# Attention with position bias plus a top-two mixture-of-experts feed-forward layer

A Trainium2 kernel in raw Bass, and a series of changes to it. Each change is traced through the code, then its result is given.

The kernel runs 32 sequences of 256 rows through attention with 16 heads and a per-head position bias, then sends every row to two of eight experts. Each engine walks the sequences in order, and at sequence `HALF` = 18 all of them work through 71 expert blocks of 256 rows. Position biases pass through `gst`, are stored to the DRAM buffer `skew` by `write_unit`, and come back shifted into `extra` by `read_unit`; five of the eight units of a sequence are made one sequence ahead. Expert weights and rows are staged in DRAM (`w1_d`, `w2_d`, `x_place`, `y_place`) and moved by the sync and Pool queues. Explicit semaphores order everything, with DMAs counting in steps of 16.

## The inputs

The reference program's inputs, by name, type and shape:

~~~text
L0_attn_X: float32 [32, 256, 128]
L0_attn_Wq: float32 [128, 1024]
L0_attn_bq: float32 [1024]
L0_attn_Wk: float32 [128, 1024]
L0_attn_Wv: float32 [128, 1024]
L0_attn_Wproj: float32 [1024, 128]
L0_attn_bproj: float32 [128]
L0_attn_Wr: float32 [128, 160]
L0_attn_br: float32 [160]
L0_attn_b_nd: float32 [10, 128]
L0_ffn_router_w: float32 [8, 128]
L0_ffn_w1: float32 [8, 512, 128]
L0_ffn_b1: float32 [8, 512]
L0_ffn_w2: float32 [8, 128, 512]
L0_ffn_b2: float32 [8, 128]
~~~

## The kernel

This version passes the check below. Parts that the changes do not touch are left out, as marked.

~~~python
from contextlib import ExitStack
import concourse.bass as bass
from concourse import mybir
ALU = mybir.AluOpType
ACT = mybir.ActivationFunctionType
AX_X = mybir.AxisListType.X
F32 = mybir.dt.float32
F32R = mybir.dt.float32r
U32 = mybir.dt.uint32
I32 = mybir.dt.int32
P = 128
BANK = 512
NEG = -1.0e9
BIG = 3.0e38
EPS = 1e-5
def at(start, size):
    return slice(start, start + size) if isinstance(start, int) else bass.ds(start, size)
def here(i, h, heads, start):
    return heads if h >= 0 else i > start
def wait_from(engine, semaphore, value):
    if value > 0:
        engine.wait_ge(semaphore, value)
def build(nc, X, Wq, bq, Wk, Wv, Wproj, bproj, Wr, br, b_nd, router_w, w1, b1, w2, b2, out):
    B, T, E = X.shape
    NB, WIN = b_nd.shape
    H = Wr.shape[1] // NB
    DQ = Wq.shape[1] // H
    NX, FF, _ = w1.shape
    TILES = B * T // P
    PAIRS = H // 2
    QUADS = H // 4
    FC = FF // P
    BLOCKS = B * T // BANK
    PER = BANK // P
    TOP = 2
    ROWS = BANK // 2
    RT = ROWS // P
    STEPS = B * T // ROWS
    PLACES = (TOP * B * T - NX) // ROWS + NX
    SURE = TOP * B * T // ROWS
    HALF = B // 2 + 2
    GROUPS = H // PER
    RS = 3 * PER * NB
    RP = 2 * PER * NB
    SCALE = 1.0 / float(DQ) ** 0.5
    PB = 8
    LB = 4
    ROWS_AHEAD = 4
    WEIGHTS = 3
    XR = 2
    assert E == P and WIN == P and T == 2 * P and 2 * DQ == P and FC == 4 and NX == 8 and H == 16 and B == 32
    ctx = ExitStack()
    with ctx:
        top = [((nc.sbuf_base + 31) // 32) * 32]
        def sb(name, shape, dt=F32):
            size = 4
            for n in shape[1:]:
                size *= n
            t = nc.alloc_sbuf_tensor_at(name, shape, dt, offset=top[0])
            top[0] += (size + 31) // 32 * 32
            return t
        def sem(name):
            return ctx.enter_context(nc.semaphore(name))
# ... lines 64 to 142 left out
        top[0] = yget_at
        w_raw = sb("w_raw", [P, 2, FF])
        lgT_at = top[0]
        w_turned = sb("w_turned", [P, 2, FF])
        assert top[0] <= weights_at
        top[0] = lgT_at
        lgT = sb("lgT", [P, BANK])
        top[0] = weights_at + 4 * 2 * ROW2
        w2t = sb("w2t", [P, NX, FF])
        assert top[0] <= nc.sbuf_usable_end
        top[0] = weights_at
# ... lines 154 to 157 left out
        bproj_bc = sb("bproj_bc", [P, E])
        b1T = sb("b1T", [P, NX * FC])
        rank = sb("rank", [P, NX])
        numi = sb("numi", [P, PLACES], I32)
        assert top[0] <= weights_at + 4 * 2 * ROW2
        lg2 = sb("lg2", [P, TILES, NX])
        one2 = sb("one2", [P, TILES, NX])
# ... lines 165 to 206 left out
        rw_r = sb("rw_r", [NX, E])
        b1_r = sb("b1_r", [NX * FC, P])
        b_r = sb("b_r", [NB, WIN])
        brev = sb("brev", [NB, WIN])
# ... lines 211 to 218 left out
        ps = ctx.enter_context(nc.psum_tensor("ps", [P, 8, BANK], F32))
        ROW = 2 * P
        skew = nc.dram_tensor("skew", [2 * H * P * ROW], F32)
        x_place = nc.dram_tensor("x_place", [PLACES * ROWS + ROWS, E], F32)
        y_place = nc.dram_tensor("y_place", [PLACES * ROWS, E], F32)
        w1_d = nc.dram_tensor("w1_d", [NX, P, RAW1], F32)
        w2_d = nc.dram_tensor("w2_d", [NX, P, ROW2], F32)
        def skew_rows(tile, head, count, first, size, pitch):
            return bass.AP(skew, (tile * H + head) * P * ROW + first,
                           [[pitch, P], [P * ROW, count], [1, size]])
# ... lines 229 to 262 left out
        w2_psum = sem("w2_psum")
        w2_made = sem("w2_made")
        w2_put = sem("w2_put")
        lg_made = sem("lg_made")
        bproj_added = sem("bproj_added")
# ... lines 268 to 272 left out
        counts_taken = sem("counts_taken")
        biases_put = sem("biases_put")
        zeroed = sem("zeroed")
        w_in = [sem(f"w_in{n}") for n in range(2)]
# ... lines 277 to 332 left out
        H_BANK, Y_BANK, XB_BANK = (0, 1, 2, 3), (4, 5), (7, 6)
        S_BANK, PT_BANK, KEY_BANK, HEAD_BANK, MISC_BANK = ((0, 1), (2, 3)), 4, 5, 6, 7
        Q_MEAN_BANK, K_MEAN_BANK, V_MEAN_BANK, WR_MEAN_BANK = (0, 1), (2, 3), (0, 1), 7
        UNITS = [(0, 0, "v", 0, 0, 0), (0, 1, "g", 2, 1, 0), (0, 2, "r", 0, 0, 1), (0, 3, "g", 3, 0, 0),
                 (1, 0, "v", 0, 1, 0), (1, 1, "g", 3, 1, 0),
                 (2, 0, "v", 1, 0, 0), (2, 1, "g", 0, 0, 1), (2, 3, "g", 0, 1, 1),
                 (3, 0, "v", 1, 1, 0), (3, 1, "g", 1, 0, 1), (3, 2, "g", 1, 1, 1), (3, 3, "g", 2, 0, 1)]
        START = [(kind, k, t, 0) for _, _, kind, k, t, ahead in UNITS if ahead]
        POSITIONS_OWN = [(g, t) for _, _, kind, g, t, ahead in UNITS if kind == "g" and not ahead]
        POSITIONS_DVE = [(g, t) for _, place, kind, g, t, _ in UNITS if kind == "g" and place == 1]
        POSITIONS_AHEAD = [(g, t) for _, _, kind, g, t, ahead in UNITS if kind == "g" and ahead]
        LAG = 2
        COUNT_AT = 2
        TURN_AT = {4 * i + d: 2 * i + (d == 2) for i in range(NX // 2) for d in (1, 2)}
        ALL, UNIT_AT, TURN_UNIT = list(START), {}, []
        for i in range(B):
            for d, place_at, kind, k, t, ahead in UNITS:
                if ahead and i + 1 == B:
                    continue
                UNIT_AT.setdefault((4 * i + d, place_at), []).append(len(ALL))
                ALL.append((kind, k, t, i + ahead))
                if (d, place_at) == (1, 1) and i == COUNT_AT:
                    UNIT_AT[4 * i + d, 2] = [len(ALL)]
                    ALL.append(("c", 0, 0, i))
                if (d, place_at) in ((1, 1), (2, 1)) and 4 * i + d in TURN_AT:
                    UNIT_AT[4 * i + d, 4 - d] = [len(ALL)]
                    TURN_UNIT.append(len(ALL))
                    ALL.append(("w", TURN_AT[4 * i + d], 0, i))
        DS = 4 * B
        MOVES = (2, 3, 3, 2)
        def moves_from(q):
            at_q = [q + n for n in range(DS - q) for _ in range(MOVES[(q + n) % QUADS])]
            return at_q[:TILES * TOP]
        spread_at, fetch_at = moves_from(4 * 4 + 1), moves_from(4 * HALF + 1)
        assert spread_at[-1] < 4 * HALF - 3 and fetch_at[-1] < DS - 3
        rows_at = [spread_at[4 * j] for j in range(TILES // 2)]
        block_at = [fetch_at[8 * n + 7] for n in range(BLOCKS)]
        def add_at(n, later):
            own = QUADS * (2 * n + 2) + 1 if n + 1 < BLOCKS else 0
            return max(block_at[n] + 1 + later, own)
        def moves_at(table, q):
            return [m for m, at_q in enumerate(table) if at_q == q]
        def unit_taken(engine, n):
            kind, k, t, seq = ALL[n]
            if kind == "v":
                engine.wait_ge(val_made, 4 * seq + (2 * k + t + 1))
            elif kind == "r":
                engine.wait_ge(r_copied, seq + 1)
            elif kind == "g":
                engine.wait_ge(g_made[2 * k + t], seq + 1)
            elif kind == "w":
                engine.wait_ge(w_made, k + 1)
            else:
                engine.wait_ge(counts_taken, 1)
        block = ctx.enter_context(nc.Block())
        @block.sync
        def _(sp):
            x_v = X.rearrange("b (u p) e -> p (b u) e", p=P)
            def load_x(q):
                sp.dma_start(acc[:, 16 * q:16 * q + 16, :], x_v[:, 16 * q:16 * q + 16, :]).then_inc(x_in[q], 16)
            sp.dma_start(rw_r[:, :], router_w).then_inc(small_in, 16)
            sp.dma_start(b_r[:, :], b_nd).then_inc(small_in, 16)
            sp.dma_start(b1_r[:, :], b1.rearrange("e (c f) -> (e c) f", c=FC)).then_inc(small_in, 16)
            load_x(0)
            sp.dma_start(br_row[:, :], br.partition_broadcast(1)).then_inc(wr_in, 16)
            sp.dma_start(wr_r[:, :], Wr).then_inc(wr_in, 16)
            load_x(1)
            sp.dma_start(bq_row[:, :], bq.partition_broadcast(1)).then_inc(wq_in, 16)
            sp.dma_start(wqk_r[:, 0, :], Wq).then_inc(wq_in, 16)
            load_x(2)
# ... lines 403 to 406 left out
            sp.dma_start(skew_rows(0, 0, H, P, P, ROW),
                         fill[:, :].unsqueeze(1).broadcast_to([P, H, P])).then_inc(filled, 16)
            def write_unit(i, g, t):
                sp.wait_ge(g_made[2 * g + t], i + 1)
                wait_from(sp, skew_in[2 * g + t], i * 16)
                src = gst[:, 2 * (g % 2) + t, :].rearrange("p (h j) -> p h j", h=PER)
                sp.dma_start(skew_rows(t, PER * g, PER, 0, P, ROW), src).then_inc(skew_out[t], 16)
                if t == 1:
                    sp.dma_start(skew_rows(t, PER * g, PER, P, P, ROW), src).then_inc(skew_out[t], 16)
            def read_unit(i, g, t):
                sp.wait_ge(skew_out[t], (i * GROUPS + g + 1) * 16 * (t + 1))
                wait_from(sp, logit_made, i * PAIRS + 2 * (g + 1) - PAIRS)
                dst, src = extra[:, PER * g:PER * g + PER, t * P:(t + 1) * P], skew_rows(t, PER * g, PER, P - 1, P, ROW - 1)
                sp.dma_start(dst, src).then_inc(skew_in[2 * g + t], 16)
            def positions(i, units):
                for n, (g, t) in enumerate(units):
                    write_unit(i, g, t)
                    if n > 0:
                        read_unit(i, *units[n - 1])
                read_unit(i, *units[-1])
            def spread_weights(seq):
                par = seq % 2
                sp.wait_ge(r_low, seq + 1)
                for u in range(2 * GROUPS):
                    wait_from(sp, g_made[u], seq - 1)
                for s, part in enumerate((r_hi, r_hi, r_lo)):
                    for a in range(2):
                        sp.dma_start(rT[par][s * PER * NB:(s + 1) * PER * NB, :, a, :].bitcast(F32),
                                     part[a * PER * NB:(a + 1) * PER * NB, :].bitcast(F32).rearrange("p (k q) -> p k q", q=T)
                                     ).then_inc(r_in[par], 16)
            out_v = out.rearrange("b (u p) e -> p (b u) e", p=P)
            def store(n):
                sp.wait_ge(added, 2 * TOP * (n + 1))
                sp.wait_ge(attn_added, QUADS * (2 * n + 2))
                sp.dma_start(out_v[:, PER * n:PER * n + PER, :], acc[:, PER * n:PER * n + PER, :]).then_inc(out_done, 16)
            zeros = zero[:, :].unsqueeze(1).broadcast_to([P, RT, E])
            zero_v = x_place[:, :].rearrange("(n p r) e -> n p r e", p=P, r=RT)
            def zero_block(n):
                sp.dma_start(zero_v[n, :, :, :], zeros).then_inc(zeroed, 16)
            def zero_pads(experts_of):
                sp.wait_ge(owner_made, 1)
                for e in experts_of:
                    row = sp.value_load(pad_row[0:1, e:e + 1], min_val=0, max_val=PLACES * ROWS)
                    sp.dma_start(x_place[bass.ds(row, ROWS), :].rearrange("(p r) e -> p r e", r=RT), zeros).then_inc(zeroed, 16)
            def fetch_rows(n):
                wait_from(sp, spread[n % XR], n // XR * 128)
                sp.dma_start(xrow[:, n % XR, :, :], x_v[:, PER * n:PER * n + PER, :]).then_inc(xrow_in[n % XR], 16)
            def load_turn(e):
                if e >= 2:
                    sp.wait_ge(misc_psum, TURN_UNIT[e - 2] + 1)
                sp.dma_start(w_raw[:, e % 2, :].rearrange("f (c h) -> f c h", c=FC),
                             w1[e, :, :].rearrange("(c f) h -> f c h", c=FC)).then_inc(w_in[e % 2], 16)
            def store_turn(e):
                sp.wait_ge(w_made, e + 1)
                sp.dma_start(w1_d[e, :, 0:FF], w_turned[:, e % 2, :]).then_inc(w_out[e % 2], 16)
            def others(q):
                if q - 1 in TURN_AT:
                    store_turn(TURN_AT[q - 1])
                    if TURN_AT[q - 1] + 2 < NX:
                        load_turn(TURN_AT[q - 1] + 2)
                for n in range(SURE, PLACES):
                    if (n - SURE) // 2 == q:
                        zero_block(n)
                if 13 <= q < 17:
                    zero_pads(range(2 * (q - 13), 2 * (q - 12)))
                for n in range(BLOCKS):
                    if rows_at[2 * n] - 2 == q:
                        fetch_rows(n)
                    if block_at[n] + 4 == q:
                        store(n)
            def sequence(i, more=True):
                others(4 * i)
                write_unit(i, *POSITIONS_OWN[0])
                write_unit(i, *POSITIONS_OWN[1])
                if more:
                    spread_weights(i + 1)
                read_unit(i, *POSITIONS_OWN[0])
                read_unit(i, *POSITIONS_OWN[1])
                others(4 * i + 1)
                if i == HALF - 1:
                    first_rows(1)
                positions(i, POSITIONS_OWN[2:])
                others(4 * i + 2)
                if i == HALF - 1:
                    first_rows(2)
                if more:
                    positions(i + 1, POSITIONS_AHEAD[:2])
                    others(4 * i + 3)
                    if i == HALF - 1:
                        first_rows(3)
                    positions(i + 1, POSITIONS_AHEAD[2:])
                else:
                    others(4 * i + 3)
            spread_weights(0)
            sp.dma_start(w2_raw[:, :, :], w2.rearrange("e h f -> h e f")).then_inc(w2_in, 16)
            sp.dma_start(wproj[:, :, :], Wproj.rearrange("(k d) e -> d k e", d=P)).then_inc(proj_in, 16)
            sp.dma_start(bproj_bc[:, :], bproj.partition_broadcast(P)).then_inc(bproj_in, 16)
            sp.wait_ge(filled, 16)
            write_unit(0, *POSITIONS_AHEAD[0])
            sp.wait_ge(w2_psum, NX)
            read_unit(0, *POSITIONS_AHEAD[0])
            positions(0, POSITIONS_AHEAD[1:])
            sp.wait_ge(w2_made, NX)
            sp.dma_start(w2_d[:, :, 0:FF].rearrange("e p c -> p e c"), w2t[:, :, :]).then_inc(w2_put, 16)
            load_turn(0)
            load_turn(1)
            sp.wait_ge(small_made, 3)
            sp.dma_start(w1_d[:, :, FF:RAW1].rearrange("e p c -> p e c"),
                         b1T[:, :].rearrange("p (e c) -> p e c", c=FC)).then_inc(biases_put, 16)
            sp.dma_start(w2_d[:, :, FF:ROW2].rearrange("e p c -> p e c"), b2.partition_broadcast(P)).then_inc(biases_put, 16)
            sp.wait_ge(zero_made, 1)
            expert = {}
            def first_weights(b):
                g = b % WEIGHTS
                wait_from(sp, w1_low, b - WEIGHTS + 1)
                e = expert[b] = sp.value_load(owner[0:1, b:b + 1], min_val=0, max_val=NX - 1)
                sp.dma_start(w1raw[:, g, :], w1_d[bass.ds(e, 1), :, :].rearrange("a p c -> p (a c)")
                             ).then_inc(w1raw_in[g], 16)
            def second_weights(b):
                g = b % WEIGHTS
                wait_from(sp, y_made, b - WEIGHTS + 1)
                sp.dma_start(w2b[:, g, :], w2_d[bass.ds(expert[b], 1), :, :].rearrange("a p c -> p (a c)")
                             ).then_inc(w2b_in[g], 16)
            xp_v = x_place[:, :].rearrange("(u p) e -> p u e", p=P)
            yp_v = y_place[:, :].rearrange("(u p) e -> p u e", p=P)
            def block_rows(b, v):
                wait_from(sp, xb_psum, b - (ROWS_AHEAD - 1))
                sp.dma_start(placed[:, v, 0:RT, :], xp_v[:, RT * b:RT * b + RT, :]).then_inc(rows_in[v], 16)
            def block_out(b, u):
                sp.wait_ge(y_made, b + 1)
                sp.dma_start(yp_v[:, RT * b:RT * b + RT, :], yrow[:, u, :, :]).then_inc(y_out[u], 16)
            def experts(b, u, v):
                if b + WEIGHTS < PLACES:
                    first_weights(b + WEIGHTS)
                if b + 3 < PLACES:
                    block_rows(b + 3, (v + 3) % ROWS_AHEAD)
                if b + 1 < PLACES:
                    second_weights(b + 1)
                if b > 0:
                    block_out(b - 1, 1 - u)
            def first_rows(d):
                if d == 1:
                    for u in range(2):
                        sp.wait_ge(w_out[u], NX // 2 * 16)
                    sp.wait_ge(biases_put, 32)
                    sp.wait_ge(w2_put, 16)
                    for n in range(XR):
                        sp.wait_ge(spread[n], TILES * TOP // XR * 16)
                    first_weights(0)
                    block_rows(0, 0)
                elif d == 2:
                    first_weights(1)
                    block_rows(1, 1)
                else:
                    second_weights(0)
                    first_weights(2)
                    block_rows(2, 2)
            for i in range(HALF):
                sequence(i)
            for b in range(PLACES):
                experts(b, b % 2, b % ROWS_AHEAD)
            block_out(PLACES - 1, (PLACES - 1) % 2)
            for i in range(HALF, B):
                sequence(i, i + 1 < B)
            for n in range(BLOCKS):
                if block_at[n] + 4 >= DS:
                    store(n)
            sp.wait_ge(out_done, 16 * BLOCKS)
        XN_DVE = (5, 6, 8, 9, 11, 12, 14, 15)
        def xn_ready(engine, k):
            dve_blocks = sum(1 for b in XN_DVE if b <= k)
            if k in XN_DVE:
                engine.wait_ge(xn_dve, dve_blocks)
            else:
                engine.wait_ge(xn_pool, k + 1 - dve_blocks)
        @block.gpsimd
        def _(pool):
# ... lines 584 to 640 left out
            def round_weights(seq):
                pool.wait_ge(r_copied, seq + 1)
                if seq > 0:
                    pool.wait_ge(r_in[(seq - 1) % 2], (seq + 1) // 2 * 96)
                nc.gpsimd.tensor_copy(r_hi[:, :], r_raw[:, :]).then_inc(r_high, 1)
                pool.wait_ge(r_high, seq + 1)
                nc.gpsimd.tensor_tensor(r_lo[:, :], r_raw[:, :], r_hi[:, :].bitcast(F32), ALU.subtract).then_inc(r_low, 1)
# ... lines 648 to 665 left out
            def add_bias(k):
                if k == 0:
                    pool.wait_ge(bproj_in, 16)
                x = acc[:, PER * k:PER * k + PER, :]
                nc.gpsimd.tensor_tensor(x, x, bproj_bc[:, :].unsqueeze(1).broadcast_to([P, PER, E]),
                                        ALU.add).then_inc(bproj_added, 1)
            table_x = x_place[:, :]
            table_y = y_place[:, :]
            def spread_row(m):
                n, tile, k = m // (PER * TOP), m // TOP, m % TOP
                if m == 0:
                    pool.wait_ge(route, 2)
                    pool.wait_ge(zeroed, (PLACES - SURE + NX) * 16)
                if m % 4 == 0:
                    pool.wait_ge(xrow_made, m // 4 + 1)
# ... lines 681 to 699 left out
            def moves(q):
                for m in moves_at(spread_at, q):
                    spread_row(m)
                for m in moves_at(fetch_at, q):
                    fetch_row(m)
            def sequence(i, par, start, heads=True, more=True):
                for d in range(QUADS if heads else LAG):
                    if d == 0 and heads and more:
                        wait_from(pool, s_psum, i * PAIRS)
# ... lines 709 to 719 left out
            def split_weights(b, u):
                g = b % WEIGHTS
                pool.wait_ge(w1raw_in[g], 16 * (b // WEIGHTS + 1))
                wait_from(pool, hid_made, (b - 1) * FC)
                nc.gpsimd.tensor_copy(b1b[:, u, :], w1raw[:, g, FF:RAW1])
                nc.gpsimd.tensor_copy(w1b[:, u, 0:FF], w1raw[:, g, 0:FF]).then_inc(w1_high, 1)
                pool.wait_ge(w1_high, b + 1)
                nc.gpsimd.tensor_tensor(w1b[:, u, FF:2 * FF], w1raw[:, g, 0:FF], w1b[:, u, 0:FF].bitcast(F32),
                                        ALU.subtract).then_inc(w1_low, 1)
            for i in range(B):
                if i == HALF:
                    for b in range(PLACES):
                        split_weights(b, b % 2)
# ... lines 733 to 735 left out
        def _(act):
            for n, (dst, rows, cols) in enumerate(((rwT, P, NX), (bT, P, NB), (b1T, P, NX * FC))):
                act.wait_ge(small_psum, n + 1)
                if n == 0:
# ... lines 740 to 743 left out
            def deviations(n, first_tile, last_tile):
                act.wait_ge(var_ready, n + 1)
                nc.scalar.activation(std[:, first_tile:last_tile], var[:, first_tile:last_tile], ACT.Sqrt).then_inc(std_ready, 1)
            def turned(k):
                act.wait_ge(xnT_psum, k + 1)
                nc.scalar.copy(xnT[:, k * BANK:(k + 1) * BANK], ps[:, XT_BANK[k % 2], :]).then_inc(xnT_made, 1)
            def turned_logits(j):
                act.wait_ge(lgT_psum, j + 1)
                wait_from(act, lg_psum, j)
                nc.scalar.copy(lgT[:, :], ps[:, LGT_BANK, :]).then_inc(lgT_made, 1)
            def turned_w2(e):
                act.wait_ge(w2_psum, e + 1)
                nc.scalar.copy(w2t[:, e, :], ps[:, W2_BANK[e % 2], :]).then_inc(w2_made, 1)
            def high_weights(w, scale):
                act.wait_ge(qk_centred, 2 * w + 2)
                nc.scalar.activation(wqk_hi[:, w, :], wqk_r[:, w, :], ACT.Copy, scale=scale).then_inc(qk_high, 1)
            def values(count, seq, half, tile):
                act.wait_ge(misc_psum, count + 1)
                wait_from(act, head_psum, (seq - 1) * QUADS + (half + 1) * QUADS // 2)
                nc.scalar.copy(val[:, tile, half * BANK:(half + 1) * BANK], ps[:, MISC_BANK, :]).then_inc(val_made, 1)
            def weights(count, seq):
                act.wait_ge(misc_psum, count + 1)
                wait_from(act, r_low, seq)
                nc.scalar.copy(r_raw[:, :], ps[0:RP, MISC_BANK, :]).then_inc(r_copied, 1)
            def positions(count, seq, g, t):
                act.wait_ge(misc_psum, count + 1)
                wait_from(act, skew_out[t], (seq * GROUPS + g - 1) * 16 * (t + 1))
                nc.scalar.copy(gst[:, 2 * (g % 2) + t, :], ps[:, MISC_BANK, :]).then_inc(g_made[2 * g + t], 1)
            def turned_weights(count, j):
                act.wait_ge(misc_psum, count + 1)
                wait_from(act, w_out[j % 2], j // 2 * 16)
                nc.scalar.copy(w_turned[:, j % 2, :], ps[:, MISC_BANK, :]).then_inc(w_made, 1)
            def unit(n):
# ... lines 777 to 783 left out
                elif kind == "g" and (n < len(START) or (k, t) not in POSITIONS_DVE):
                    positions(n, seq, k, t)
            def keys(i, pair):
                act.wait_ge(key_psum, i * PAIRS + pair + 1)
                wait_from(act, s_psum, i * PAIRS + pair - 1)
                nc.scalar.copy(qk[:, pair % 2, :, :].rearrange("p n k -> p (n k)"),
                               ps[:, KEY_BANK, :]).then_inc(key_made, 1)
            def exponentials(i, pair, t):
                cols = slice(t * P, (t + 1) * P)
                act.wait_ge(logit0_made if t == 0 else logit_made, i * PAIRS + pair + 1)
                if t == 0:
                    wait_from(act, pT_psum, i * PAIRS + pair + 1 - PB // 2)
# ... lines 796 to 801 left out
            def heads_out(i, quad):
                act.wait_ge(head_psum, i * QUADS + (quad + 1))
                wait_from(act, out_psum, i * QUADS + quad)
                nc.scalar.copy(headT[:, :, :].rearrange("p n t -> p (n t)"),
                               ps[:, HEAD_BANK, :]).then_inc(head_made, 1)
            def sequence(i, start, heads=True, more=True):
                def units(d, place):
                    for n in UNIT_AT.get((4 * i + d, place), []):
                        unit(n)
                for d in range(QUADS if heads else LAG):
                    to_come = heads and (d + 1 < QUADS or more)
                    later = (i, 2 * (d + 1)) if d + 1 < QUADS else (i + 1, 0)
                    units(d, 0)
                    if to_come:
# ... lines 816 to 833 left out
            def experts(b, u):
                if b + 1 < PLACES:
                    if b == 0:
                        act.wait_ge(skew_out[1], (HALF * GROUPS + 1) * 32)
                    high_part(b + 1, 1 - u)
                for c in range(FC):
                    if c == 0:
                        wait_from(act, y_psum, b - 1)
                        act.wait_ge(w1_low, b + 1)
                    act.wait_ge(hid_psum, b * FC + c + 1)
                    nc.scalar.activation(hid[:, u, c, :], ps[:, H_BANK[c], 0:ROWS], ACT.Gelu,
                                         bias=b1b[:, u, c:c + 1]).then_inc(hid_made, 1)
            def high_part(b, u):
                act.wait_ge(xb_psum, b + 1)
                wait_from(act, hid_psum, (b - 1) * FC)
                nc.scalar.copy(xb_hi[u][:, :], ps[:, XB_BANK[u], 0:ROWS]).then_inc(xb_high, 1)
            deviations(0, 0, 16)
# ... lines 851 to 872 left out
            for i in range(B):
                if i == HALF:
                    high_part(0, 0)
                    for b in range(PLACES):
# ... lines 877 to 880 left out
        def _(dve):
            chain = [0]
            def link(ins):
                chain[0] += 1
                ins.then_inc(route_chain, 1)
                dve.wait_ge(route_chain, chain[0])
            def take_stats(q):
                dve.wait_ge(x_in[q], 16)
                for n in range(16 * q, 16 * q + 16):
                    ins = nc.vector.bn_stats(stats[:, n, :], acc[:, n, :])
                ins.then_inc(stats_made, 1)
# ... lines 892 to 903 left out
            def inverse_deviations(n, lo, hi):
                dve.wait_ge(std_ready, n + 1)
                nc.vector.reciprocal(rstd[:, lo:hi], std[:, lo:hi]).then_inc(rstd_ready, 1)
            def centre(dst, bank, cols, made):
                nc.vector.scalar_tensor_tensor(out=dst, in0=ps[:, bank, 0:cols], scalar=-1.0 / E, in1=dst,
                                               op0=ALU.mult, op1=ALU.add).then_inc(made, 1)
# ... lines 910 to 942 left out
            def low_weights(w, scale):
                dve.wait_ge(qk_high, w + 1)
                nc.vector.scalar_tensor_tensor(out=wqk_lo[:, w, :], in0=wqk_r[:, w, :], scalar=scale,
                                               in1=wqk_hi[:, w, :].bitcast(F32), op0=ALU.mult,
                                               op1=ALU.subtract).then_inc(qk_low, 1)
            def keep_logits(j):
                dve.wait_ge(lg_psum, j + 1)
                src = ps[:, LG_BANK, :].rearrange("p (t c x) -> p t c x", t=PER, c=PER)
                nc.vector.tensor_copy(lg[:, 16 * j:16 * j + 16, :].rearrange("p (c t) e -> p t c e", c=PER),
                                      src[:, :, :, 0:NX]).then_inc(lg_made, 1)
            dve.wait_ge(mean_psum, 3)
            for k in range(2):
                centre(wqk_r[:, 0, k * BANK:(k + 1) * BANK], Q_MEAN_BANK[k], BANK, qk_centred)
            inverse_deviations(1, 16, TILES)
            dve.wait_ge(mean_psum, 5)
            for k in range(2):
                centre(wqk_r[:, 1, k * BANK:(k + 1) * BANK], K_MEAN_BANK[k], BANK, qk_centred)
            dve.wait_ge(rstd_ready, 2)
            norm_block(5)
            dve.wait_ge(mean_psum, 7)
            for k in range(2):
                centre(wv_r[:, k * BANK:(k + 1) * BANK], V_MEAN_BANK[k], BANK, wv_centred)
            dve.wait_ge(qk_centred, 4)
            low_weights(0, 1.0)
            norm_block(6)
            low_weights(1, -SCALE)
            norm_block(8)
            norm_block(9)
            keep_logits(0)
            norm_block(11)
            norm_block(12)
            keep_logits(1)
            norm_block(14)
            norm_block(15)
            keep_logits(2)
            keep_logits(3)
            dve.wait_ge(lg_made, 4)
            dve.wait_ge(w2_put, 16)
            dve.wait_ge(scan_const, 2 + NX)
            dve.wait_ge(mask_made, 6)
            wide = [P, TILES, NX]
            ranks = rank[:, :].unsqueeze(1).broadcast_to(wide)
            upto_all = scan[1]
            def over(v):
                return v[:, :].unsqueeze(2).broadcast_to(wide)
            def sums(dst, src, d, size):
                nc.vector.tensor_copy(dst[:, 0:d], src[:, 0:d])
                link(nc.vector.tensor_tensor(dst[:, d:], src[:, d:], src[:, 0:size - d], ALU.add))
            def routing(q):
                if q == 0:
                    link(nc.vector.tensor_reduce(m1[:, :], lg[:, :, :], AX_X, ALU.max))
                    link(nc.vector.tensor_tensor(one2[:, :, :], lg[:, :, :], over(m1), ALU.is_equal))
                elif q == 1:
                    link(nc.vector.tensor_tensor(one2[:, :, :], one2[:, :, :], ranks, ALU.mult))
                    link(nc.vector.tensor_reduce(r1[:, :], one2[:, :, :], AX_X, ALU.max))
                elif q == 2:
                    link(nc.vector.tensor_tensor(one1[:, :, :], one2[:, :, :], over(r1), ALU.is_equal))
                    link(nc.vector.scalar_tensor_tensor(out=lg2[:, :, :], in0=one1[:, :, :], scalar=-BIG,
                                                        in1=lg[:, :, :], op0=ALU.mult, op1=ALU.add))
                elif q == 3:
                    link(nc.vector.tensor_reduce(m2[:, :], lg2[:, :, :], AX_X, ALU.max))
                    link(nc.vector.tensor_tensor(one2[:, :, :], lg2[:, :, :], over(m2), ALU.is_equal))
                elif q == 4:
                    link(nc.vector.tensor_tensor(one2[:, :, :], one2[:, :, :], ranks, ALU.mult))
                    link(nc.vector.tensor_reduce(r1[:, :], one2[:, :, :], AX_X, ALU.max))
# ... lines 1008 to 1033 left out
                elif q == 11:
# ... lines 1035 to 1037 left out
                    link(nc.vector.tensor_reduce(owner_f[:, :], past[:, :, :], AX_X, ALU.add))
                    link(nc.vector.tensor_scalar(owner[:, 0:PLACES], owner_f[:, :], float(NX - 1), None, ALU.min))
                elif q == 12:
                    link(nc.vector.tensor_tensor(first[:, :], ends[0][:, :], nblk[:, :], ALU.subtract))
# ... lines 1042 to 1062 left out
            def take_counts(n):
                dve.wait_ge(misc_psum, n + 1)
                nc.vector.tensor_copy(counts[:, :, :], ps[:, MISC_BANK, 0:2 * NX].rearrange("p (a e) -> p a e", a=2)
                                      ).then_inc(counts_taken, 1)
# ... lines 1067 to 1083 left out
            def bias_sums(i, pair):
# ... lines 1085 to 1087 left out
                for t in range(2):
# ... lines 1089 to 1093 left out
                    for n in range(2):
                        h = 2 * pair + n
                        ins = nc.vector.tensor_tensor_reduce(
                            out=logit[:, h % LB, cols], in0=ps[:, b + n, cols], in1=extra[:, h, cols],
                            scale=1.0, scalar=BIG, op0=ALU.add, op1=ALU.min, accum_out=low[:, h % LB, t:t + 1])
                    ins.then_inc(logit0_made if t == 0 else logit_made, 1)
            def positions(n):
                _, g, t, seq = ALL[n]
                dve.wait_ge(misc_psum, n + 1)
                wait_from(dve, skew_out[t], (seq * GROUPS + g - 1) * 16 * (t + 1))
                nc.vector.tensor_copy(gst[:, 2 * (g % 2) + t, :], ps[:, MISC_BANK, :]).then_inc(g_made[2 * g + t], 1)
            def inverses(i, quad):
                h = 4 * quad % PB
                dve.wait_ge(prob_made, i * PAIRS + 2 * quad + 2)
                wait_from(dve, norm_made, 8 * (i * QUADS + quad - 1))
                nc.vector.reciprocal(inv[:, h:h + 4, :], total[:, h:h + 4, :]).then_inc(inv_made, 1)
            def sequence(i, start, heads=True, more=True):
                for d in range(QUADS if heads else LAG):
                    q = QUADS * i + d
                    if here(i, d - 1, heads, start):
                        inverses(i, d - 1)
                    if heads:
# ... lines 1116 to 1118 left out
                        for n in UNIT_AT.get((q, 1), []):
                            if ALL[n][0] == "g":
                                positions(n)
                    if here(i, d - 1, heads, start):
                        copy_probs(i, 2 * (d - 1))
# ... lines 1124 to 1141 left out
            def add_heads(i, quad):
                dve.wait_ge(out_psum, i * QUADS + (quad + 1))
                wait_from(dve, attn_added, i * QUADS + quad)
                seq = i if quad >= 0 else i - 1
                dve.wait_ge(bproj_added, seq // 2 + 1)
                for later in range(TOP):
# ... lines 1148 to 1152 left out
            def add_rows(n, d):
                k, par = d // 2, n % 2
                if d == 0:
                    dve.wait_ge(fetched[par], (n // 2 + 1) * (PER * TOP * 16))
                    dve.wait_ge(attn_added, min(QUADS * (2 * n + 2), add_at(n, 0) - 1))
                if d == 2:
                    dve.wait_ge(attn_added, min(QUADS * (2 * n + 2), add_at(n, 1) - 1))
                if d >= 2:
                    dve.wait_ge(added, 2 * TOP * n + (d - 1))
# ... lines 1162 to 1167 left out
            def low_x(b, u):
                dve.wait_ge(xb_high, b + 1)
                if b == 1:
                    dve.wait_ge(skew_out[1], (HALF * GROUPS + 1) * 32)
                wait_from(dve, hid_psum, (b - 1) * FC)
                nc.vector.tensor_tensor(xb_lo[u][:, :], ps[:, XB_BANK[u], 0:ROWS], xb_hi[u][:, :].bitcast(F32),
                                        ALU.subtract).then_inc(xb_low, 1)
            def block_y(b, u, k):
                dve.wait_ge(y_psum, b + 1)
                wait_from(dve, y_out[u], k * 16)
                nc.vector.tensor_tensor(yrow[:, u, :, :], ps[:, Y_BANK[u], 0:ROWS].rearrange("p (t e) -> p t e", t=RT),
                                        w2b[:, b % WEIGHTS, FF:ROW2].unsqueeze(1).broadcast_to([P, RT, E]),
                                        ALU.add).then_inc(y_made, 1)
            def experts(b, u, k):
                if b + 1 < PLACES:
                    low_x(b + 1, 1 - u)
                if b > 0:
                    block_y(b - 1, 1 - u, k if u == 1 else k - 1)
            for i in range(B):
                if i == HALF:
                    low_x(0, 0)
                    for b in range(PLACES):
# ... lines 1190 to 1199 left out
        def _(pe):
# ... lines 1201 to 1206 left out
            def column_sums(bank, weights, bias):
                cols = BANK if bank != WR_MEAN_BANK else H * NB
                mm = nc.tensor.matmul(ps[:, bank, 0:cols], ones[:, :], weights, start=True, stop=bias is None)
                if bias is not None:
                    mm = nc.tensor.matmul(ps[:, bank, 0:cols], minus[:, :], bias, start=False, stop=True)
                mm.then_inc(mean_psum, 1)
            def turn(k):
                xn_ready(pe, k)
                wait_from(pe, xnT_made, k - 1)
                for n in range(PER):
                    mm = nc.tensor.transpose(ps[:, XT_BANK[k % 2], n * P:(n + 1) * P], xn[:, k % 3, n, :], ident[:, :])
                mm.then_inc(xnT_psum, 1)
# ... lines 1219 to 1228 left out
            def router_back(j):
                pe.wait_ge(lgT_made, j + 1)
                wait_from(pe, lg_made, j)
                for t in range(PER):
                    mm = nc.tensor.transpose(ps[:, LG_BANK, t * P:(t + 1) * P], lgT[:, t * P:(t + 1) * P], ident[:, :])
                mm.then_inc(lg_psum, 1)
            def turn_w2(e):
                wait_from(pe, w2_made, e - 1)
                for c in range(FC):
                    mm = nc.tensor.transpose(ps[:, W2_BANK[e % 2], c * P:(c + 1) * P], w2_raw[:, e, c * P:(c + 1) * P], ident[:, :])
                mm.then_inc(w2_psum, 1)
            def product(dst, parts, start=True, stop=True):
                (a_hi, a_lo), (b_hi, b_lo) = parts
                nc.tensor.matmul(dst, a_hi, b_hi, start=start, stop=False)
                nc.tensor.matmul(dst, a_hi, b_lo, start=False, stop=False)
                return nc.tensor.matmul(dst, a_lo, b_hi, start=False, stop=stop)
            def turn_x(b, v, turn):
                if b == 1:
                    pe.wait_ge(attn_added, HALF * QUADS - 2)
                pe.wait_ge(rows_in[v], 16 * turn + 16)
                wait_from(pe, xb_low, b - 1)
# ... lines 1250 to 1252 left out
            def expert_in(b, u, k):
                pe.wait_ge(w1_low, b + 1)
                pe.wait_ge(xb_low, b + 1)
                for c in range(FC):
                    wait_from(pe, hid_made, (b - 1) * FC + c + 1)
                    f = slice(c * P, (c + 1) * P)
                    product(ps[:, H_BANK[c], 0:ROWS], ((w1b[:, u, f], w1b[:, u, FF + c * P:FF + (c + 1) * P]),
                                                  (xb_hi[u][:, :], xb_lo[u][:, :]))).then_inc(hid_psum, 1)
            def expert_out(b, u, k):
                pe.wait_ge(hid_made, (b + 1) * FC)
                g = b % WEIGHTS
                pe.wait_ge(w2b_in[g], b // WEIGHTS * 16 + 16)
# ... lines 1265 to 1270 left out
            def experts(b, u, k, v, turn):
                if b + 1 < PLACES:
                    turn_x(b + 1, (v + 1) % ROWS_AHEAD, turn + (v + 1) // ROWS_AHEAD)
                expert_in(b, u, k)
                if b > 0:
                    expert_out(b - 1, 1 - u, k if u == 1 else k - 1)
# ... lines 1277 to 1303 left out
            def units(i, d, place):
                for n in UNIT_AT.get((QUADS * i + d, place), []):
                    unit_taken(pe, n - 1)
                    unit(n)
# ... lines 1308 to 1434 left out
            router_back(3)
            pe.wait_ge(w2_made, NX)
            pe.wait_ge(lg_made, 4)
            for i in range(B):
                if i == HALF:
                    unit_taken(pe, UNIT_AT[QUADS * HALF, 0][0] - 1)
                    turn_x(0, 0, 0)
                    pe.wait_ge(logit_made, HALF * PAIRS)
                    pe.wait_ge(pT_made, HALF * PAIRS - 2)
                    pe.wait_ge(key_made, HALF * PAIRS + 2)
                    for b in range(PLACES):
                        experts(b, b % 2, b // 2, b % ROWS_AHEAD, b // ROWS_AHEAD)
# ... lines 1447 to 1450 left out
_INS = ['L0_attn_X', 'L0_attn_Wq', 'L0_attn_bq', 'L0_attn_Wk', 'L0_attn_Wv', 'L0_attn_Wproj', 'L0_attn_bproj',
        'L0_attn_Wr', 'L0_attn_br', 'L0_attn_b_nd', 'L0_ffn_router_w', 'L0_ffn_w1', 'L0_ffn_b1', 'L0_ffn_w2', 'L0_ffn_b2']
_OUTS = [((32, 256, 128), 'float32')]
def kernel(**inputs):
# ... lines 1455 to 1460 left out
    for name in _INS:
        a = _np.ascontiguousarray(inputs[name])
        arrays[f"in_{name}_dram"] = a
        args.append(nc.dram_tensor(f"in_{name}_dram", a.shape, _mybir.dt.from_np(a.dtype), kind="ExternalInput").ap())
    for i, (shape, dtype) in enumerate(_OUTS):
        dt = _mybir.dt.from_np(_np.dtype(dtype))
        args.append(nc.dram_tensor(f"out_{i}_dram", shape, dt, kind="ExternalOutput").ap())
# ... lines 1468 to 1472 left out
~~~

## The check

Each version is built for the chip and then run in the instruction-level simulator with its race detector on. The run must end, and the outputs must be finite and agree with the reference within bounds. A version can fail by a data race (a PSUM bank conflict among them), a semaphore race, a deadlock, NaN or inf, wrong values, a read of memory that it has not written, or a refusal by the build. The simulator fills memory that was never written with NaN and refuses most reads of bytes that still belong to an earlier tile.

## Change 1, to the kernel above

This one passes the check and is taken as given; some later changes start from it.

~~~diff
--- before.py
+++ after.py
@@ -464,11 +464,18 @@
                     store_turn(TURN_AT[q - 1])
                     if TURN_AT[q - 1] + 2 < NX:
                         load_turn(TURN_AT[q - 1] + 2)
-                for n in range(SURE, PLACES):
-                    if (n - SURE) // 2 == q:
-                        zero_block(n)
-                if 13 <= q < 17:
-                    zero_pads(range(2 * (q - 13), 2 * (q - 12)))
+                if q == 1:
+                    load_turn(1)
+                if q == 6:
+                    sp.dma_start(w1_d[:, :, FF:RAW1].rearrange("e p c -> p e c"),
+                                 b1T[:, :].rearrange("p (e c) -> p e c", c=FC)).then_inc(biases_put, 16)
+                if q == 7:
+                    sp.dma_start(w2_d[:, :, FF:ROW2].rearrange("e p c -> p e c"),
+                                 b2.partition_broadcast(P)).then_inc(biases_put, 16)
+                if 3 <= q < 3 + PLACES - SURE:
+                    zero_block(SURE + q - 3)
+                if 13 <= q < 16:
+                    zero_pads(range(3 * (q - 13), min(3 * (q - 12), NX)))
                 for n in range(BLOCKS):
                     if rows_at[2 * n] - 2 == q:
                         fetch_rows(n)
@@ -501,19 +508,16 @@
             sp.dma_start(w2_raw[:, :, :], w2.rearrange("e h f -> h e f")).then_inc(w2_in, 16)
             sp.dma_start(wproj[:, :, :], Wproj.rearrange("(k d) e -> d k e", d=P)).then_inc(proj_in, 16)
             sp.dma_start(bproj_bc[:, :], bproj.partition_broadcast(P)).then_inc(bproj_in, 16)
+            load_turn(0)
             sp.wait_ge(filled, 16)
             write_unit(0, *POSITIONS_AHEAD[0])
+            for e in range(0, NX, 2):
+                sp.wait_ge(w2_made, e + 2)
+                sp.dma_start(w2_d[e:e + 2, :, 0:FF].rearrange("e p c -> p e c"), w2t[:, e:e + 2, :]).then_inc(w2_put, 16)
             sp.wait_ge(w2_psum, NX)
             read_unit(0, *POSITIONS_AHEAD[0])
             positions(0, POSITIONS_AHEAD[1:])
-            sp.wait_ge(w2_made, NX)
-            sp.dma_start(w2_d[:, :, 0:FF].rearrange("e p c -> p e c"), w2t[:, :, :]).then_inc(w2_put, 16)
-            load_turn(0)
-            load_turn(1)
             sp.wait_ge(small_made, 3)
-            sp.dma_start(w1_d[:, :, FF:RAW1].rearrange("e p c -> p e c"),
-                         b1T[:, :].rearrange("p (e c) -> p e c", c=FC)).then_inc(biases_put, 16)
-            sp.dma_start(w2_d[:, :, FF:ROW2].rearrange("e p c -> p e c"), b2.partition_broadcast(P)).then_inc(biases_put, 16)
             sp.wait_ge(zero_made, 1)
             expert = {}
             def first_weights(b):
@@ -549,7 +553,7 @@
                     for u in range(2):
                         sp.wait_ge(w_out[u], NX // 2 * 16)
                     sp.wait_ge(biases_put, 32)
-                    sp.wait_ge(w2_put, 16)
+                    sp.wait_ge(w2_put, 16 * NX // 2)
                     for n in range(XR):
                         sp.wait_ge(spread[n], TILES * TOP // XR * 16)
                     first_weights(0)
@@ -977,7 +981,7 @@
             keep_logits(2)
             keep_logits(3)
             dve.wait_ge(lg_made, 4)
-            dve.wait_ge(w2_put, 16)
+            dve.wait_ge(w2_put, 16 * NX // 2)
             dve.wait_ge(scan_const, 2 + NX)
             dve.wait_ge(mask_made, 6)
             wide = [P, TILES, NX]
~~~

## Change 2, on top of change 1

~~~diff
--- before.py
+++ after.py
@@ -501,7 +501,11 @@
                     others(4 * i + 3)
                     if i == HALF - 1:
                         first_rows(3)
-                    positions(i + 1, POSITIONS_AHEAD[2:])
+                    if i == HALF - 1:
+                        write_unit(HALF, *POSITIONS_AHEAD[2])
+                        write_unit(HALF, *POSITIONS_AHEAD[3])
+                    else:
+                        positions(i + 1, POSITIONS_AHEAD[2:])
                 else:
                     others(4 * i + 3)
             spread_weights(0)
@@ -546,6 +550,12 @@
                     block_rows(b + 3, (v + 3) % ROWS_AHEAD)
                 if b + 1 < PLACES:
                     second_weights(b + 1)
+                if b == 0:
+                    read_unit(HALF, *POSITIONS_AHEAD[2])
+                    write_unit(HALF, *POSITIONS_AHEAD[4])
+                if b == 1:
+                    read_unit(HALF, *POSITIONS_AHEAD[3])
+                    read_unit(HALF, *POSITIONS_AHEAD[4])
                 if b > 0:
                     block_out(b - 1, 1 - u)
             def first_rows(d):
~~~

The change issues two of the last three ahead units' skew writes for sequence `HALF` before the expert stage, and moves their reads and the third unit's write and read into `experts`. Two things are to be checked: whether each `read_unit` waits on a `skew_out` count that includes its own unit's write, and whether no engine's wait before those transfers depends on them.

In sequence 18 the last three ahead units are (1,0), (1,1) and (2,0). `skew_out[0]` gains 16 per unit and stands at 73 × 16 = 1168 after (0,0). `skew_out[1]` gains 32 per unit and stands at 2336 after (0,1). The reads of those two units have already waited for both counts. The early writes raise them to 1184 and 2368. Block 0 reads (1,0) at 1184 and only then writes (2,0), to 1200. Block 1 reads (1,1) at 2368 and (2,0) at 1200. Each threshold includes that unit's own write.

On the sync queue, block 0 first waits for `w1_low` 1, and block 1 for `w1_low` 2 and `xb_psum` 1; `first_rows` has issued the loads behind all three. Writing (2,0) needs `g_made[4]` at 19, and ACT's copy for it waits for `skew_out[0]` 1168, which is (0,0). The expert stage's other waits include `logit_made` 144, which ends with sequence 17, and `skew_out[1]` 2336, which (0,1) supplies. These counts come before the moved transfers, so no circle closes.

Verdict: it passes the check.

Result: the version passed the check.

## Change 3, to the kernel above

~~~diff
--- before.py
+++ after.py
@@ -494,7 +494,11 @@
                     others(4 * i + 3)
                     if i == HALF - 1:
                         first_rows(3)
-                    positions(i + 1, POSITIONS_AHEAD[2:])
+                    if i == HALF - 1:
+                        write_unit(HALF, *POSITIONS_AHEAD[2])
+                        write_unit(HALF, *POSITIONS_AHEAD[3])
+                    else:
+                        positions(i + 1, POSITIONS_AHEAD[2:])
                 else:
                     others(4 * i + 3)
             spread_weights(0)
@@ -542,6 +546,12 @@
                     block_rows(b + 3, (v + 3) % ROWS_AHEAD)
                 if b + 1 < PLACES:
                     second_weights(b + 1)
+                if b == 0:
+                    read_unit(HALF, *POSITIONS_AHEAD[2])
+                    write_unit(HALF, *POSITIONS_AHEAD[4])
+                if b == 1:
+                    read_unit(HALF, *POSITIONS_AHEAD[3])
+                    read_unit(HALF, *POSITIONS_AHEAD[4])
                 if b > 0:
                     block_out(b - 1, 1 - u)
             def first_rows(d):
~~~

The change splits `positions` for the last three ahead units of sequence `HALF`, leaving two writes before the expert blocks and placing the remaining write and all three reads in blocks 0 and 1. Two things are to be checked: whether `skew_out` and `skew_in` still count each unit once in the expected order, and whether `extra` and `gst` are free when the moved transfers touch them.

For sequence 18, `POSITIONS_AHEAD[2:]` is (1,0), (1,1), (2,0). With (0,0) and (0,1) landed, `skew_out[0]` is 1168 and `skew_out[1]` is 2336. The two early writes take them to 1184 and 2368. Block 0's read of (1,0) waits for 1184 before the (2,0) write is issued, which goes to 1200; block 1's reads wait for 2368 and 1200. At most one unit's stores are outstanding per semaphore at each wait, and `skew_in[2]`, `skew_in[3]` and `skew_in[4]` each gain 16, reaching 304.

The reads overwrite `extra` heads 4 to 7 and 8 to 11. `read_unit` waits for `logit_made` 140 and 142, the counts of sequence 17's pairs 3 and 5, which are the last readers of those heads.

The three units sit in `gst` slots 2, 3 and 0. The next copies into them are (3,0), (3,1) and sequence 19's (0,0). They wait for `skew_out` counts 1184, 2368 and 1200, which are the stores out of those slots. Each source stays whole until its store has landed.

Verdict: it passes the check.

Result: the version passed the check.

## Change 4, on top of change 3

~~~diff
--- before.py
+++ after.py
@@ -495,8 +495,8 @@
                     if i == HALF - 1:
                         first_rows(3)
                     if i == HALF - 1:
-                        write_unit(HALF, *POSITIONS_AHEAD[2])
-                        write_unit(HALF, *POSITIONS_AHEAD[3])
+                        for g, t in POSITIONS_AHEAD[2:]:
+                            write_unit(HALF, g, t)
                     else:
                         positions(i + 1, POSITIONS_AHEAD[2:])
                 else:
~~~

The change makes the step before the expert stage call `write_unit` for all of `POSITIONS_AHEAD[2:]`, with the calls in `experts` left as they are. Two things are to be checked: whether each unit of `HALF` is written once, so that `skew_out[0]` matches the thresholds in `read_unit` and `positions`, and whether no write to `skew` is in flight when `read_unit` reads the same rows.

`POSITIONS_AHEAD[2:]` is (1,0), (1,1), (2,0). The loop writes all three for sequence 18, and `experts` at `b == 0` still calls `write_unit(HALF, *POSITIONS_AHEAD[4])`. Unit (2,0) is written twice, so `skew_out[0]` would run 1168, 1184, 1200, 1216 before (3,0) is written. `read_unit(18, 3, 0)` waits for exactly 1216, which the repeated write supplies without (3,0). That is a second fault, but the sync queue comes to it only in `sequence(18)`.

Block 0's `read_unit(HALF, *POSITIONS_AHEAD[2])` stands before the repeated write. It waits for (72 + 1 + 1) × 16 = 1184, from 1168 after (0,0). The writes of (1,0) and (2,0) have both been issued by then, and each adds 16 to `skew_out[0]`. The Trainium skill ("DMA: Bandwidth & Descriptors") states that a DMA's increments come from engines finishing independently, and that two DMAs in flight on one semaphore can fill each other's count.

The wait can thus pass with part of (1,0) still on its way, and `extra` would take stale rows. It is a semaphore race, harmful on a chip as well.

Verdict: it fails with a semaphore race.

Result: the version failed with a semaphore race.

~~~text
SemaphoreRace: SP (I-1663) waits for semaphore $214 skew_out0 >= 1184, which can be met by SP (I-1633) (incremented it to 1184) and also by SP (I-1640) (incremented it to 1200): on hardware the wait may pass after either.
~~~

## Change 5, on top of change 2

~~~diff
--- before.py
+++ after.py
@@ -359,7 +359,7 @@
                     TURN_UNIT.append(len(ALL))
                     ALL.append(("w", TURN_AT[4 * i + d], 0, i))
         DS = 4 * B
-        MOVES = (2, 3, 3, 2)
+        MOVES = (1, 3, 3, 3)
         def moves_from(q):
             at_q = [q + n for n in range(DS - q) for _ in range(MOVES[(q + n) % QUADS])]
             return at_q[:TILES * TOP]
@@ -563,7 +563,7 @@
                     for u in range(2):
                         sp.wait_ge(w_out[u], NX // 2 * 16)
                     sp.wait_ge(biases_put, 32)
-                    sp.wait_ge(w2_put, 16 * NX // 2)
+                    sp.wait_ge(w2_put, 16)
                     for n in range(XR):
                         sp.wait_ge(spread[n], TILES * TOP // XR * 16)
                     first_weights(0)
~~~

The change redistributes the row moves per step through `MOVES` and lowers the `w2_put` wait in `first_rows` from `16 * NX // 2` to 16. Two things are to be checked: whether all four stores into `w2_d` are ordered before `second_weights` reads it, and whether the schedules derived from `spread_at` and `fetch_at` keep their assertions and order each buffer's refill after its last use.

Four stores into `w2_d` add 16 each to `w2_put`, 64 in all. DVE keeps `dve.wait_ge(w2_put, 16 * NX // 2)`, placed above the definition of `bias_sums`, so every `logit_made` increment follows it on a queue that the Trainium skill ("PSUM — Partial Sum Buffer") calls strict FIFO. In `sequence(17)` the sync queue runs `read_unit` for (2,1), which waits for `logit_made` 134, before `first_rows(1)`. All four stores have landed there. The wait for 16 is already settled, and `second_weights(0)` comes later still.

Both tables start at `MOVES` index 1, so four steps carry 3, 3, 3, 1 moves, still ten. The last of 128 falls 50 steps after the first: 67 < 69 and 123 < 125, so both assertions hold.

`fetch_rows(n)` refills `xrow` after `spread[n % XR]` reaches `n // XR * 128`, every move of that slot's earlier blocks. Only moves numbered 8 modulo 10 shift, one step earlier; `8 * n + 7` is odd, so `block_at`, and with it `add_at` and the stores, is unchanged. On the fetch side, with at most three moves a step, move 8n stays at least three steps after `block_at[n - 2]`, past both `add_at` steps of block n − 2, which used the same slot.

Verdict: it passes the check.

Result: the version passed the check.

## Change 6, on top of change 1

~~~diff
--- before.py
+++ after.py
@@ -359,7 +359,7 @@
                     TURN_UNIT.append(len(ALL))
                     ALL.append(("w", TURN_AT[4 * i + d], 0, i))
         DS = 4 * B
-        MOVES = (2, 3, 3, 2)
+        MOVES = (1, 3, 3, 3)
         def moves_from(q):
             at_q = [q + n for n in range(DS - q) for _ in range(MOVES[(q + n) % QUADS])]
             return at_q[:TILES * TOP]
@@ -553,7 +553,7 @@
                     for u in range(2):
                         sp.wait_ge(w_out[u], NX // 2 * 16)
                     sp.wait_ge(biases_put, 32)
-                    sp.wait_ge(w2_put, 16 * NX // 2)
+                    sp.wait_ge(w2_put, 16)
                     for n in range(XR):
                         sp.wait_ge(spread[n], TILES * TOP // XR * 16)
                     first_weights(0)
~~~

The change sets `MOVES` to `(1, 3, 3, 3)` and makes `first_rows` wait for 16 on `w2_put` where it waited for `16 * NX // 2`. Two things are to be checked: whether `rows_at` and `block_at` still place `fetch_rows`, `spread_row` and `add_rows` in an order free of circular waits, and whether the waits `first_rows` passes imply that every part of `w2_d` has landed.

From steps 17 and 73 four steps now carry 3, 3, 3, 1 moves where they carried 3, 3, 2, 2. Only moves numbered 8 modulo 10 shift, one step earlier. `fetch_rows(n)` runs at `rows_at[2 * n] - 2` and waits for the moves of its slot's blocks up to n − 2, the last being move 8n − 9. With at most three moves a step, that move is at least three steps before move 8n, hence ahead of the fetch that waits for it. `spread_row` reads the same table, so both shift together. `block_at` uses move `8 * n + 7`, an odd number, so `add_at` and the steps of `store` do not change. By the same spacing, block n's first fetch comes at least three steps after `block_at[n - 2]`, past both `add_at` steps of block n − 2. The order stays free of circles.

`w2_put` totals 64 from four stores. DVE waits for `16 * NX // 2` = 64 above the definition of `bias_sums`, which raises `logit_made`, on a strict FIFO queue by the Trainium skill ("PSUM — Partial Sum Buffer"). Before `first_rows(1)` the sync queue has waited for `logit_made` 134 in `read_unit` for (2,1) of sequence 17. The wait for `biases_put` 32 covers the bias columns, so every part of `w2_d` has landed when the wait for 16 is met.

Verdict: it passes the check.

Result: the version passed the check.
